# A change to a kernel

A Trainium2 kernel in raw Bass. Each change is traced through the code before it is run; then its result is given, and at the end why.

## The inputs

The reference program's inputs, by name, type and shape:

~~~text
L0_attn_x: float32 [16, 512, 256]
L0_attn_W_in: float32 [512, 256]
L0_attn_W_state: float32 [128, 256]
L0_attn_W_dt: float32 [128, 256]
L0_attn_b_dt: float32 [128]
L0_attn_A_log: float32 [128]
L0_attn_W_C: float32 [256, 128]
L0_attn_D: float32 [256]
L0_attn_W_out: float32 [256, 256]
L0_ffn_W_r: float32 [256, 256]
L0_ffn_W_k: float32 [256, 256]
L0_ffn_W_v: float32 [256, 256]
L0_ffn_mu_r: float32 [256]
L0_ffn_mu_k: float32 [256]
L0_c: float32 [16, 256]
L0_wmod: float32 [256, 1536]
~~~

## The kernel

This version passes the check below.

~~~python
from contextlib import ExitStack
import numpy as np
import concourse.bass as bass
from concourse import mybir
F32 = mybir.dt.float32
F32R = mybir.dt.float32r
ALU = mybir.AluOpType
ACT = mybir.ActivationFunctionType
P = 128
EPS = 1e-5
RATE_EPS = 1e-4
DT_MAX = 10.0
GATE_MIN = 0.25
def before(eng, sem, count):
    if not isinstance(count, int) or count > 0:
        eng.wait_ge(sem, count)
def adaln_block(nc, x_tok_d, x_ch_d, w_d, wmod_d, c_d, cols_d, ident_d, out_d):
    NB, T, C = x_tok_d.shape
    CH = C // P
    TT = T // P
    NS = P
    EXP_MAX = float(np.expm1(DT_MAX))
    with ExitStack() as ctx:
        def sb(name, shape, dt=F32):
            return ctx.enter_context(nc.sbuf_tensor(name, shape, dt))
        def sem(name):
            return ctx.enter_context(nc.semaphore(name))
        w_in = sb("w_in", [P, w_d.shape[1]])
        w_early = w_in[:, 0:CH * 3 * C].rearrange("p (c n) -> p c n", c=CH)
        w_late = w_in[:, CH * 3 * C:CH * 7 * C].rearrange("p (c n) -> p c n", c=CH)
        w_y = w_in[:, CH * 7 * C:]
        IN_U, DT_STATE, GATE = 0, C, C + 2 * NS
        MIX_K, MIX_R, MIX_V, OUT = 0, C, 2 * C, 3 * C
        wmod = sb("wmod", [P, CH, 6 * C])
        w_front = sb("w_front", [P, CH, 2 * NS])
        wf_hi = sb("wf_hi", [P, CH, 2 * NS + C], F32R)
        wf_lo = sb("wf_lo", [P, CH, 2 * NS + C], F32R)
        wl_hi = sb("wl_hi", [P, CH, 3 * C], F32R)
        wl_lo = sb("wl_lo", [P, CH, 3 * C], F32R)
        ident = sb("ident", [P, P])
        cols = sb("cols", [P, 8])
        c_sb = sb("c_sb", [P, CH * NB])
        c_silu = sb("c_silu", [P, CH * NB])
        mod = sb("mod", [P, 12, NB])
        gate_abs = sb("gate_abs", [P, CH, NB])
        gate_sgn = sb("gate_sgn", [P, CH, NB])
        rate = sb("rate", [P, 3])
        half_neg = sb("half_neg", [P, TT])
        eps = sb("eps", [P, TT])
        B_DT, A_LOG, D0, MU_R, MU_K = 0, 1, 2, 4, 6
        x_tok = sb("x_tok", [P, 2, TT, C])
        x_ch = sb("x_ch", [P, 2, CH, T])
        x1 = sb("x1", [P, 2, CH, T])
        stats1 = sb("stats1", [P, TT, 6])
        mv1 = sb("mv1", [P, 5, TT])
        rstd1 = sb("rstd1", [P, TT])
        xn1 = sb("xn1", [P, TT, C])
        stats2 = sb("stats2", [P, TT, 6])
        mv2 = sb("mv2", [P, 5, TT])
        rstd2 = sb("rstd2", [P, TT])
        xn2 = sb("xn2", [P, TT, C])
        h = sb("h", [P, 2, CH, T])
        h_hi = sb("h_hi", [P, CH, T], F32R)
        h_lo = sb("h_lo", [P, CH, T], F32R)
        dt_e = sb("dt_e", [P, T])
        dt_l = sb("dt_l", [P, T])
        decay = sb("decay", [P, T])
        drive = sb("drive", [P, T])
        state = sb("state", [P, T])
        silu = sb("silu", [P, CH, T])
        yg = sb("yg", [P, CH, T])
        z = sb("z", [P, CH, T])
        h2 = sb("h2", [P, CH, T + 1])
        h2_diff = sb("h2_diff", [P, CH, T])
        xr = sb("xr", [P, CH, T])
        xr_hi = sb("xr_hi", [P, CH, T], F32R)
        xr_lo = sb("xr_lo", [P, CH, T], F32R)
        xk = sb("xk", [P, CH, T])
        xk_hi = sb("xk_hi", [P, CH, T], F32R)
        xk_lo = sb("xk_lo", [P, CH, T], F32R)
        k_relu = sb("k_relu", [P, CH, T])
        k_act = sb("k_act", [P, CH, T])
        k_hi = sb("k_hi", [P, CH, T], F32R)
        k_lo = sb("k_lo", [P, CH, T], F32R)
        r_tanh = sb("r_tanh", [P, CH, T])
        r_gate = sb("r_gate", [P, CH, T])
        x2 = sb("x2", [P, CH, T])
        rv = sb("rv", [P, CH, T])
        slot = [ctx.enter_context(nc.psum_tensor(f"slot{i}", [P, CH, T], F32)) for i in range(4)]
        ps_front, ps_y = slot[0], slot[0]
        ps_gate, ps_o = slot[1], slot[1]
        ps_h2, ps_k = slot[2], slot[2]
        ps_x1 = slot[2][:].rearrange("p a b -> p (a b)").rearrange("p (t c) -> p t c", t=TT)
        ps_v, ps_h, ps_r = slot[3], slot[3], slot[3]
        s_wl, s_wy = sem("w_late_in"), sem("w_y_in")
        s_w, s_wmod, s_wmod2, s_cols, s_c, s_id = sem("w_in"), sem("wmod_first_in"), sem("wmod_rest_in"), sem("cols_in"), sem("c_in"), sem("ident_in")
        s_xt = [sem("x_tok_in0"), sem("x_tok_in1")]
        s_xc = [sem("x_ch_in0"), sem("x_ch_in1")]
        s_out = [sem("x2_out0"), sem("x2_out1")]
        mod1_ps, mod1_ok = sem("mod1_ps"), sem("mod1_ok")
        csilu_ok, mod_ps, mod_ok, front_ps, front_ok = sem("csilu_ok"), sem("mod_ps"), sem("mod_ok"), sem("front_ps"), sem("front_ok")
        mod_step, rate_step, rate_exp, rate_ln, rate_ok = sem("mod_step"), sem("rate_step"), sem("rate_exp"), sem("rate_ln"), sem("rate_ok")
        wl_hi_ok, wl_lo_ok = sem("wl_hi_ok"), sem("wl_lo_ok")
        wsplit_hi, wsplit_lo, consts_ok = sem("wsplit_hi"), sem("wsplit_lo"), sem("consts_ok")
        t1_ps, dt_ps, b_ps, g_ps, y_ps, o_ps = sem("t1_ps"), sem("dt_ps"), sem("b_ps"), sem("g_ps"), sem("y_ps"), sem("o_ps")
        t2_ps, t3_ps, k_ps, r_ps, v_ps = sem("t2_ps"), sem("t3_ps"), sem("k_ps"), sem("r_ps"), sem("v_ps")
        h_ok, hhi_ok, e_ok, l_ok, decay_ok, h2_ok = sem("h_ok"), sem("hhi_ok"), sem("e_ok"), sem("l_ok"), sem("decay_ok"), sem("h2_ok")
        silu_ok, relu_ok, tanh_ok, rgate_ok = sem("silu_ok"), sem("relu_ok"), sem("tanh_ok"), sem("rgate_ok")
        st1_ok, mv1_ok, xn1_ok, st2_ok, mv2_ok, xn2_ok = sem("st1_ok"), sem("mv1_ok"), sem("xn1_ok"), sem("st2_ok"), sem("mv2_ok"), sem("xn2_ok")
        halves1_ok, spread1_ok, halves2_ok, spread2_ok = sem("halves1_ok"), sem("spread1_ok"), sem("halves2_ok"), sem("spread2_ok")
        clip_ok, drive_ok, state_ok, yg_ok, z_ok, x1_ok = sem("clip_ok"), sem("drive_ok"), sem("state_ok"), sem("yg_ok"), sem("z_ok"), sem("x1_ok")
        xk_ok, xr_ok, rv_ok = sem("xk_ok"), sem("xr_ok"), sem("rv_ok")
        xkhi_ok, xklo_ok = sem("xkhi_ok"), sem("xklo_ok")
        xrhi_ok, xrlo_ok, khi_ok, klo_ok = sem("xrhi_ok"), sem("xrlo_ok"), sem("khi_ok"), sem("klo_ok")
        hlo_ok, diff_ok, kact_ok, x2_ok = sem("hlo_ok"), sem("diff_ok"), sem("kact_ok"), sem("x2_ok")
        var1_ok, rstd1_ok, var2_ok, rstd2_ok = sem("var1_ok"), sem("rstd1_ok"), sem("var2_ok"), sem("rstd2_ok")
        def col(j):
            return cols[:, j:j + 1]
        def mod_at(j, k):
            return mod[:, j, bass.ds(k, 1)]
        def number(m, r):
            return 2 * m + r
        def turn(m, r):
            return m + r // 2 + 1
        def schedule(eng, iteration):
            for k in range(3):
                iteration(0, k)
            with eng.Fori(1, NB // 2 - 2) as m:
                for r in (1, 2):
                    iteration(m, r)
            for k in range(NB - 3, NB + 2):
                iteration(0, k)
        def only(m, r, k):
            return isinstance(m, int) and 2 * m + r == k
        def runs(m, r, first, last):
            return not isinstance(m, int) or first <= 2 * m + r <= last
        block = ctx.enter_context(nc.Block())
        @block.sync
        def _(sp):
            sp.dma_start(x_tok[:, 0], x_tok_d[0].rearrange("(t p) c -> p t c", p=P)).then_inc(s_xt[0], 16)
            sp.dma_start(w_in[:, 0:CH * 3 * C], w_d[:, 0:CH * 3 * C]).then_inc(s_w, 16)
            wmod_cols = wmod_d.rearrange("(c p) n -> p c n", p=P)
            sp.dma_start(wmod[:, :, 0:2 * C], wmod_cols[:, :, 0:2 * C]).then_inc(s_wmod, 16)
            sp.dma_start(w_y, w_d[:, CH * 7 * C:]).then_inc(s_wy, 16)
            sp.dma_start(wmod[:, :, 2 * C:], wmod_cols[:, :, 2 * C:]).then_inc(s_wmod2, 16)
            sp.dma_start(x_tok[:, 1], x_tok_d[1].rearrange("(t p) c -> p t c", p=P)).then_inc(s_xt[1], 16)
            sp.dma_start(w_in[:, CH * 3 * C:CH * 7 * C], w_d[:, CH * 3 * C:CH * 7 * C]).then_inc(s_wl, 16)
            sp.dma_start(x_ch[:, 0], x_ch_d[0].rearrange("(c p) t -> p c t", p=P)).then_inc(s_xc[0], 16)
            def iteration(m, r):
                k = number(m, r)
                if runs(m, r, 0, NB - 3):
                    before(sp, xn1_ok, k + 1)
                    sp.dma_start(x_tok[:, r % 2], x_tok_d[bass.ds(k + 2, 1)].rearrange("b (t p) c -> p (b t) c", p=P)).then_inc(s_xt[r % 2], 16)
                if runs(m, r, 0, NB - 2):
                    q = (r + 1) % 2
                    before(sp, x1_ok, k)
                    sp.dma_start(x_ch[:, q], x_ch_d[bass.ds(k + 1, 1)].rearrange("b (c p) t -> p (b c) t", p=P)).then_inc(s_xc[q], 16)
                if runs(m, r, 2, NB + 1):
                    before(sp, x2_ok, k - 1)
                    sp.dma_start(out_d[bass.ds(k - 2, 1)].rearrange("b (c p) t -> p (b c) t", p=P), x2[:]).then_inc(s_out[r % 2], 16)
            schedule(sp, iteration)
            for q in range(2):
                sp.wait_ge(s_out[q], 16 * (NB // 2))
        @block.tensor
        def _(pe):
            def product(out, w, at, x):
                for d in range(CH):
                    for c in range(CH):
                        last = nc.tensor.matmul(out[:, d, :], w[:, c, at + d * P:at + (d + 1) * P], x[:, c, :],
                                                start=(c == 0), stop=(c == CH - 1))
                return last
            def split_product(outs, w_hi, w_lo, at, x_hi, x_lo, low_there=None, count=0):
                for w, x, first, final in ((w_hi, x_hi, True, False), (w_lo, x_hi, False, False), (w_hi, x_lo, False, True)):
                    if final and low_there is not None:
                        before(pe, low_there, count)
                    for d, out in enumerate(outs):
                        for c in range(CH):
                            last = nc.tensor.matmul(out, w[:, c, at + d * P:at + (d + 1) * P], x[:, c, :],
                                                    start=(first and c == 0), stop=(final and c == CH - 1))
                return last
            def modulation(first, n, out):
                for j in range(n):
                    for c in range(CH):
                        last = nc.tensor.matmul(out[:, j * NB:(j + 1) * NB], wmod[:, c, (first + j) * P:(first + j + 1) * P],
                                                c_silu[:, c * NB:(c + 1) * NB], start=(c == 0), stop=(c == CH - 1))
                return last
            pe.wait_ge(s_w, 16)
            for a in range(CH):
                for c in range(CH):
                    last = nc.tensor.matmul(slot[1][:, a, 0:2 * NS], w_early[:, c, IN_U + a * P:IN_U + (a + 1) * P], w_early[:, c, DT_STATE:DT_STATE + 2 * NS],
                                            start=(c == 0), stop=(c == CH - 1))
            last.then_inc(front_ps, 1)
            def to_channels(out, x):
                for c in range(CH):
                    for t in range(TT):
                        last = nc.tensor.transpose(out[:, c, t * P:(t + 1) * P], x[:, t, c * P:(c + 1) * P], ident[:])
                return last
            pe.wait_ge(s_id, 16)
            pe.wait_ge(xn1_ok, 1)
            to_channels(ps_h, xn1).then_inc(t1_ps, 1)
            pe.wait_ge(s_wmod, 16)
            pe.wait_ge(csilu_ok, 1)
            modulation(0, 4, slot[2][:, 0, :]).then_inc(mod1_ps, 1)
            def iteration(m, r):
                k = number(m, r)
                if runs(m, r, 0, NB - 1):
                    if only(m, r, 0):
                        pe.wait_ge(wsplit_lo, 2)
                    before(pe, hhi_ok, k + 1)
                    before(pe, yg_ok, k)
                    split_product([ps_front[:, 0, :]], wf_hi, wf_lo, 0, h_hi, h_lo, hlo_ok, k + 1).then_inc(dt_ps, 1)
                    split_product([ps_front[:, 1, :]], wf_hi, wf_lo, NS, h_hi, h_lo).then_inc(b_ps, 1)
                    before(pe, x1_ok, k)
                    split_product([ps_gate[:, d, :] for d in range(CH)], wf_hi, wf_lo, 2 * NS, h_hi, h_lo).then_inc(g_ps, 1)
                    if only(m, r, 0):
                        pe.wait_ge(s_wmod2, 16)
                        modulation(4, 8, slot[2][:, 1, :]).then_inc(mod_ps, 1)
                        pe.wait_ge(xn1_ok, 2)
                        pe.wait_ge(h_ok, 1)
                        to_channels(ps_h, xn1).then_inc(t1_ps, 1)
                        pe.wait_ge(s_wy, 16)
                    before(pe, state_ok, k + 1)
                    for d in range(CH):
                        last = nc.tensor.matmul(ps_y[:, d, :], w_y[:, d * P:(d + 1) * P], state[:], start=True, stop=True)
                    last.then_inc(y_ps, 1)
                if runs(m, r, 1, NB - 1):
                    before(pe, xn2_ok, k)
                    to_channels(ps_h2, xn2).then_inc(t3_ps, 1)
                if runs(m, r, 2, NB + 1):
                    before(pe, khi_ok, k - 1)
                    before(pe, tanh_ok, k - 1)
                    if runs(m, r, 2, NB):
                        split_product([ps_v[:, d, :] for d in range(CH)], wl_hi, wl_lo, MIX_V, k_hi, k_lo, klo_ok, k - 1).then_inc(v_ps, 1)
                    else:
                        product(ps_v, w_late, MIX_V, k_act).then_inc(v_ps, 1)
                if only(m, r, NB):
                    before(pe, xn2_ok, k)
                    to_channels(ps_h2, xn2).then_inc(t3_ps, 1)
                    before(pe, xk_ok, k)
                    product(ps_k, w_late, MIX_K, xk).then_inc(k_ps, 1)
                    before(pe, xr_ok, k)
                    before(pe, rv_ok, k - 1)
                    product(ps_r, w_late, MIX_R, xr).then_inc(r_ps, 1)
                if runs(m, r, 0, NB - 1):
                    if only(m, r, 0):
                        pe.wait_ge(s_wl, 16)
                    before(pe, z_ok, k + 1)
                    before(pe, silu_ok, k + 1)
                    product(ps_o, w_late, OUT, z).then_inc(o_ps, 1)
                if runs(m, r, 1, NB - 2):
                    before(pe, xn1_ok, k + 2)
                    before(pe, h_ok, k + 1)
                    before(pe, rv_ok, k - 1)
                    to_channels(ps_h, xn1).then_inc(t1_ps, 1)
                if runs(m, r, 1, NB - 1):
                    if only(m, r, 1):
                        pe.wait_ge(wl_lo_ok, 1)
                    before(pe, xkhi_ok, k)
                    split_product([ps_k[:, d, :] for d in range(CH)], wl_hi, wl_lo, MIX_K, xk_hi, xk_lo, xklo_ok, k).then_inc(k_ps, 1)
                if runs(m, r, 1, NB - 1):
                    before(pe, xrhi_ok, k)
                    before(pe, rv_ok, k - 1)
                    if runs(m, r, 1, NB - 2):
                        before(pe, h_ok, k + 2)
                    split_product([ps_r[:, d, :] for d in range(CH)], wl_hi, wl_lo, MIX_R, xr_hi, xr_lo, xrlo_ok, k).then_inc(r_ps, 1)
                if runs(m, r, 0, NB - 1):
                    before(pe, x1_ok, k + 1)
                    before(pe, relu_ok, k)
                    if only(m, r, 0):
                        pe.wait_ge(mod_ok, 1)
                    for t in range(TT):
                        for c in range(CH):
                            last = nc.tensor.transpose(ps_x1[:, t, c * P:(c + 1) * P], x1[:, r % 2, c, t * P:(t + 1) * P], ident[:])
                    last.then_inc(t2_ps, 1)
            schedule(pe, iteration)
        @block.scalar
        def _(act):
            act.dma_start(c_sb[:], c_d).then_inc(s_c, 16)
            act.dma_start(cols[:], cols_d).then_inc(s_cols, 16)
            act.dma_start(ident[:], ident_d).then_inc(s_id, 16)
            act.wait_ge(s_c, 16)
            nc.scalar.activation(c_silu[:], c_sb[:], ACT.Silu).then_inc(csilu_ok, 1)
            nc.scalar.preload_act_table_set("natural_log_exp_and_others")
            act.wait_ge(rate_step, 2)
            nc.scalar.activation(rate[:, 1:2], rate[:, 0:1], ACT.Exp, scale=-1.0).then_inc(rate_exp, 1)
            act.wait_ge(rate_exp, 1)
            nc.scalar.activation(rate[:, 2:3], rate[:, 1:2], ACT.Ln, bias=1.0).then_inc(rate_ln, 1)
            def h_evac(k, q):
                before(act, t1_ps, k + 1)
                before(act, z_ok, k - 1)
                for c in range(CH):
                    last = nc.scalar.activation(h[:, q, c, :], ps_h[:, c, :], ACT.Identity, bias=mod_at(c, k), scale=mod_at(2 + c, k))
                last.then_inc(h_ok, 1)
                before(act, h_ok, k + 1)
                before(act, g_ps, k)
                nc.scalar.copy(h_hi[:], h[:, q]).then_inc(hhi_ok, 1)
            act.wait_ge(mod1_ok, 1)
            h_evac(0, 0)
            def high_part(hi, x, there, used, done, k):
                before(act, there, k + 1)
                before(act, used, k)
                nc.scalar.copy(hi[:], x[:]).then_inc(done, 1)
            def iteration(m, r):
                k = number(m, r)
                if runs(m, r, 0, NB - 1):
                    nc.scalar.preload_act_table_set("natural_log_exp_and_others")
                    before(act, dt_ps, k + 1)
                    nc.scalar.activation(dt_e[:], ps_front[:, 0, :], ACT.Exp, bias=col(B_DT)).then_inc(e_ok, 1)
                    before(act, clip_ok, k + 1)
                    nc.scalar.activation(dt_l[:], dt_e[:], ACT.Ln, bias=1.0).then_inc(l_ok, 1)
                    before(act, l_ok, k + 1)
                    before(act, state_ok, k)
                    if only(m, r, 0):
                        act.wait_ge(rate_ok, 1)
                    nc.scalar.activation(decay[:], dt_l[:], ACT.Exp, scale=rate[:, 0:1]).then_inc(decay_ok, 1)
                nc.scalar.preload_act_table_set("silu_and_others")
                if runs(m, r, 0, NB - 1):
                    before(act, g_ps, k + 1)
                    before(act, yg_ok, k)
                    nc.scalar.activation(silu[:], ps_gate[:], ACT.Silu).then_inc(silu_ok, 1)
                if only(m, r, 0):
                    act.wait_ge(s_wl, 16)
                    nc.scalar.copy(wl_hi[:], w_late[:, :, 0:OUT]).then_inc(wl_hi_ok, 1)
                if runs(m, r, 2, NB + 1):
                    before(act, r_ps, k - 1)
                    nc.scalar.activation(r_tanh[:], ps_r[:], ACT.Tanh, scale=0.5).then_inc(tanh_ok, 1)
                    before(act, tanh_ok, k - 1)
                    before(act, rv_ok, k - 2)
                    for c in range(CH):
                        last = nc.scalar.activation(r_gate[:, c, :], r_tanh[:, c, :], ACT.Identity, bias=mod_at(10 + c, k - 2), scale=mod_at(10 + c, k - 2))
                    last.then_inc(rgate_ok, 1)
                if only(m, r, 1):
                    act.wait_ge(mod_ok, 1)
                if runs(m, r, 1, NB):
                    before(act, t3_ps, k)
                    before(act, xr_ok, k - 1)
                    for c in range(CH):
                        last = nc.scalar.activation(h2[:, c, 1:T + 1], ps_h2[:, c, :], ACT.Identity, bias=mod_at(6 + c, k - 1), scale=mod_at(8 + c, k - 1))
                    last.then_inc(h2_ok, 1)
                if runs(m, r, 1, NB - 1):
                    high_part(xk_hi, xk, xk_ok, k_ps, xkhi_ok, k - 1)
                    high_part(xr_hi, xr, xr_ok, r_ps, xrhi_ok, k - 1)
                if runs(m, r, 0, NB - 2):
                    h_evac(k + 1, (r + 1) % 2)
                if runs(m, r, 1, NB):
                    before(act, k_ps, k)
                    nc.scalar.activation(k_relu[:], ps_k[:], ACT.Relu).then_inc(relu_ok, 1)
                    before(act, relu_ok, k)
                    before(act, v_ps, k - 1)
                    before(act, klo_ok, k - 1)
                    if runs(m, r, 1, NB - 1):
                        nc.scalar.activation(k_hi[:], k_relu[:], ACT.Square)
                    nc.scalar.activation(k_act[:], k_relu[:], ACT.Square).then_inc(khi_ok, 1)
            schedule(act, iteration)
        @block.vector
        def _(dve):
            steps = [0]
            def chained(sem_, ins, count=None):
                steps[0] += 1
                ins.then_inc(sem_, 1)
                dve.wait_ge(sem_, steps[0])
            def statistics(x, st, st_ok):
                for t in range(TT):
                    last = nc.vector.bn_stats(st[:, t, :], x[:, t, :])
                last.then_inc(st_ok, 1)
            def mean_variance(st, mv, st_ok, halves_ok, spread_ok, mv_ok, k):
                before(dve, st_ok, k + 1)
                nc.vector.tensor_tensor(mv[:, 2, :], st[:, :, 1], st[:, :, 4], ALU.subtract)
                nc.vector.tensor_tensor(mv[:, 3, :], st[:, :, 2], st[:, :, 5], ALU.add).then_inc(halves_ok, 1)
                before(dve, halves_ok, k + 1)
                nc.vector.scalar_tensor_tensor(mv[:, 0, :], mv[:, 2, :], -0.5, st[:, :, 1], ALU.mult, ALU.add)
                nc.vector.scalar_tensor_tensor(mv[:, 4, :], mv[:, 2, :], 0.25, mv[:, 2, :], ALU.mult, ALU.mult).then_inc(spread_ok, 1)
                before(dve, spread_ok, k + 1)
                nc.vector.scalar_tensor_tensor(mv[:, 1, :], mv[:, 3, :], 1.0 / C, mv[:, 4, :], ALU.mult, ALU.add).then_inc(mv_ok, 1)
            def normalise(xn, x, mv, rstd, done):
                for t in range(TT):
                    last = nc.vector.tensor_scalar(xn[:, t, :], x[:, t, :], mv[:, 0, t:t + 1], rstd[:, t:t + 1], ALU.subtract, ALU.mult)
                last.then_inc(done, 1)
            def ln1_stats(k, q, n):
                before(dve, s_xt[q], 16 * n)
                statistics(x_tok[:, q], stats1, st1_ok)
                mean_variance(stats1, mv1, st1_ok, halves1_ok, spread1_ok, mv1_ok, k)
            def ln1_apply(k, q):
                before(dve, rstd1_ok, k + 1)
                before(dve, t1_ps, k)
                normalise(xn1, x_tok[:, q], mv1, rstd1, xn1_ok)
            nc.vector.memset(half_neg[:], -0.5)
            nc.vector.memset(eps[:], EPS)
            nc.vector.memset(h2[:, :, 0:1], 0.0).then_inc(consts_ok, 1)
            ln1_stats(0, 0, 1)
            dve.wait_ge(s_cols, 16)
            nc.vector.tensor_scalar(rate[:, 1:2], col(A_LOG), -1.0, None, ALU.mult).then_inc(rate_step, 1)
            dve.wait_ge(rate_step, 1)
            nc.vector.tensor_tensor(rate[:, 0:1], rate[:, 1:2], col(A_LOG), ALU.max).then_inc(rate_step, 1)
            ln1_apply(0, 0)
            dve.wait_ge(front_ps, 1)
            nc.vector.tensor_copy(w_front[:], slot[1][:, :, 0:2 * NS]).then_inc(front_ok, 1)
            dve.wait_ge(front_ok, 1)
            nc.vector.tensor_copy(wf_hi[:, :, 0:2 * NS], w_front[:])
            nc.vector.tensor_copy(wf_hi[:, :, 2 * NS:], w_early[:, :, GATE:GATE + C]).then_inc(wsplit_hi, 1)
            dve.wait_ge(wsplit_hi, 1)
            nc.vector.tensor_tensor(wf_lo[:, :, 0:2 * NS], w_front[:], wf_hi[:, :, 0:2 * NS].bitcast(F32), ALU.subtract).then_inc(wsplit_lo, 1)
            nc.vector.tensor_tensor(wf_lo[:, :, 2 * NS:], w_early[:, :, GATE:GATE + C], wf_hi[:, :, 2 * NS:].bitcast(F32), ALU.subtract).then_inc(wsplit_lo, 1)
            dve.wait_ge(mod1_ps, 1)
            chained(mod_step, nc.vector.tensor_copy(mod[:, 0:4, :], slot[2][:, 0, 0:4 * NB].rearrange("p (j b) -> p j b", b=NB)))
            nc.vector.tensor_scalar(mod[:, 2:4, :], mod[:, 2:4, :], 1.0, None, ALU.add).then_inc(mod1_ok, 1)
            dve.wait_ge(rate_ln, 1)
            nc.vector.tensor_scalar(rate[:, 0:1], col(A_LOG), 0.0, RATE_EPS, ALU.max, ALU.add).then_inc(rate_step, 1)
            dve.wait_ge(rate_step, 3)
            nc.vector.tensor_tensor(rate[:, 0:1], rate[:, 0:1], rate[:, 2:3], ALU.add).then_inc(rate_step, 1)
            dve.wait_ge(rate_step, 4)
            nc.vector.tensor_scalar(rate[:, 0:1], rate[:, 0:1], -1.0, None, ALU.mult).then_inc(rate_ok, 1)
            ln1_stats(1, 1, 1)
            def rest_of_modulation():
                dve.wait_ge(mod_ps, 1)
                chained(mod_step, nc.vector.tensor_copy(mod[:, 4:12, :], slot[2][:, 1, 0:8 * NB].rearrange("p (j b) -> p j b", b=NB)))
                chained(mod_step, nc.vector.tensor_scalar(mod[:, 8:10, :], mod[:, 8:10, :], 1.0, None, ALU.add))
                for j, scale in ((4, 1.0), (10, 0.5)):
                    g = mod[:, j:j + CH, :]
                    chained(mod_step, nc.vector.tensor_scalar(gate_abs[:], g, -1.0, None, ALU.mult))
                    chained(mod_step, nc.vector.tensor_tensor(gate_abs[:], gate_abs[:], g, ALU.max))
                    chained(mod_step, nc.vector.tensor_scalar(gate_abs[:], gate_abs[:], GATE_MIN, scale, ALU.max, ALU.mult))
                    chained(mod_step, nc.vector.tensor_scalar(gate_sgn[:], g, 0.0, 2.0, ALU.is_ge, ALU.mult))
                    chained(mod_step, nc.vector.tensor_scalar(gate_sgn[:], gate_sgn[:], -1.0, None, ALU.add))
                    chained(mod_step, nc.vector.tensor_tensor(g, gate_sgn[:], gate_abs[:], ALU.mult))
                nc.vector.sem_inc(mod_ok, 1)
            def low_part(lo, x, hi, there, used, done, k):
                before(dve, there, k + 1)
                before(dve, used, k)
                nc.vector.tensor_tensor(lo[:], x[:], hi[:].bitcast(F32), ALU.subtract).then_inc(done, 1)
            def mix(out, mu, done):
                for c in range(CH):
                    last = nc.vector.scalar_tensor_tensor(out[:, c, :], h2_diff[:, c, :], col(mu + c), h2[:, c, 0:T], ALU.mult, ALU.add)
                last.then_inc(done, 1)
            def iteration(m, r):
                k = number(m, r)
                p = r % 2
                front, middle, tail = runs(m, r, 0, NB - 1), runs(m, r, 1, NB), runs(m, r, 2, NB + 1)
                if middle:
                    before(dve, t2_ps, k)
                    statistics(ps_x1, stats2, st2_ok)
                if front:
                    before(dve, e_ok, k + 1)
                    nc.vector.tensor_scalar(dt_e[:], dt_e[:], EXP_MAX, None, ALU.min).then_inc(clip_ok, 1)
                if middle:
                    mean_variance(stats2, mv2, st2_ok, halves2_ok, spread2_ok, mv2_ok, k - 1)
                if front:
                    before(dve, decay_ok, k + 1)
                    before(dve, b_ps, k + 1)
                    nc.vector.scalar_tensor_tensor(drive[:], decay[:], 1.0, ps_front[:, 1, :], ALU.subtract, ALU.mult).then_inc(drive_ok, 1)
                    before(dve, drive_ok, k + 1)
                    before(dve, y_ps, k)
                    nc.vector.tensor_tensor_scan(state[:], decay[:], drive[:], 0.0, ALU.mult, ALU.subtract).then_inc(state_ok, 1)
                if only(m, r, 0):
                    ln1_apply(1, 1)
                if middle:
                    before(dve, rstd2_ok, k)
                    before(dve, t3_ps, k - 1)
                    normalise(xn2, ps_x1, mv2, rstd2, xn2_ok)
                if front:
                    before(dve, y_ps, k + 1)
                    before(dve, silu_ok, k + 1)
                    nc.vector.tensor_tensor(yg[:], silu[:], ps_y[:], ALU.mult).then_inc(yg_ok, 1)
                    before(dve, yg_ok, k + 1)
                    before(dve, o_ps, k)
                    before(dve, h_ok, k + 1)
                    for c in range(CH):
                        last = nc.vector.scalar_tensor_tensor(z[:, c, :], h[:, p, c, :], col(D0 + c), yg[:, c, :], ALU.mult, ALU.add)
                    last.then_inc(z_ok, 1)
                if only(m, r, 0):
                    rest_of_modulation()
                if runs(m, r, 1, NB - 2):
                    ln1_apply(k + 1, (r + 1) % 2)
                if tail:
                    before(dve, v_ps, k - 1)
                    before(dve, rgate_ok, k - 1)
                    before(dve, x2_ok, k - 2)
                    nc.vector.tensor_tensor(rv[:], r_gate[:], ps_v[:], ALU.mult).then_inc(rv_ok, 1)
                    if only(m, r, NB + 1):
                        before(dve, rv_ok, k - 1)
                        before(dve, s_out[(r + 1) % 2], 16 * turn(m, r - 3))
                        nc.vector.tensor_tensor(x2[:], x1[:, p], rv[:], ALU.add).then_inc(x2_ok, 1)
                if middle:
                    if only(m, r, NB):
                        before(dve, h2_ok, k)
                        nc.vector.tensor_tensor(h2_diff[:], h2[:, :, 1:T + 1], h2[:, :, 0:T], ALU.subtract).then_inc(diff_ok, 1)
                    before(dve, diff_ok, k)
                    before(dve, xkhi_ok, k - 1)
                    mix(xk, MU_K, xk_ok)
                if middle:
                    before(dve, xrlo_ok, k - 1)
                    mix(xr, MU_R, xr_ok)
                    if runs(m, r, 1, NB - 1):
                        low_part(xk_lo, xk, xk_hi, xkhi_ok, k_ps, xklo_ok, k - 1)
                if front:
                    before(dve, o_ps, k + 1)
                    before(dve, s_xc[p], 16 * turn(m, r))
                    before(dve, x2_ok, k - 1)
                    for c in range(CH):
                        last = nc.vector.scalar_tensor_tensor(x1[:, p, c, :], ps_o[:, c, :], mod_at(4 + c, k), x_ch[:, p, c, :], ALU.mult, ALU.add)
                    last.then_inc(x1_ok, 1)
                if runs(m, r, 0, NB - 3):
                    ln1_stats(k + 2, p, turn(m, r + 2))
            schedule(dve, iteration)
        @block.gpsimd
        def _(pool):
            def inv_std(mv, rstd, mv_ok, var_ok, rstd_ok, k):
                before(pool, mv_ok, k + 1)
                nc.gpsimd.tensor_tensor(rstd[:], mv[:, 1, :], eps[:], ALU.add).then_inc(var_ok, 1)
                before(pool, var_ok, k + 1)
                nc.gpsimd.tensor_tensor(rstd[:], rstd[:], half_neg[:], ALU.pow).then_inc(rstd_ok, 1)
            def low_part(lo, x, hi, there, used, done, k):
                before(pool, there, k + 1)
                before(pool, used, k)
                nc.gpsimd.tensor_tensor(lo[:], x, hi[:].bitcast(F32), ALU.subtract).then_inc(done, 1)
            pool.wait_ge(consts_ok, 1)
            inv_std(mv1, rstd1, mv1_ok, var1_ok, rstd1_ok, 0)
            low_part(h_lo, h[:, 0], h_hi, hhi_ok, g_ps, hlo_ok, 0)
            def iteration(m, r):
                k = number(m, r)
                p = r % 2
                if runs(m, r, 0, NB - 2):
                    inv_std(mv1, rstd1, mv1_ok, var1_ok, rstd1_ok, k + 1)
                if runs(m, r, 1, NB):
                    inv_std(mv2, rstd2, mv2_ok, var2_ok, rstd2_ok, k - 1)
                if runs(m, r, 1, NB - 1):
                    before(pool, h2_ok, k)
                    before(pool, xr_ok, k - 1)
                    nc.gpsimd.tensor_tensor(h2_diff[:], h2[:, :, 1:T + 1], h2[:, :, 0:T], ALU.subtract).then_inc(diff_ok, 1)
                if runs(m, r, 2, NB):
                    before(pool, rv_ok, k - 1)
                    before(pool, s_out[(r + 1) % 2], 16 * turn(m, r - 3))
                    nc.gpsimd.tensor_tensor(x2[:], x1[:, p], rv[:], ALU.add).then_inc(x2_ok, 1)
                if runs(m, r, 1, NB - 1):
                    low_part(xr_lo, xr[:], xr_hi, xrhi_ok, r_ps, xrlo_ok, k - 1)
                if runs(m, r, 0, NB - 2):
                    low_part(h_lo, h[:, (r + 1) % 2], h_hi, hhi_ok, g_ps, hlo_ok, k + 1)
                if only(m, r, 0):
                    pool.wait_ge(wl_hi_ok, 1)
                    nc.gpsimd.tensor_tensor(wl_lo[:], w_late[:, :, 0:OUT], wl_hi[:].bitcast(F32), ALU.subtract).then_inc(wl_lo_ok, 1)
                if runs(m, r, 1, NB - 1):
                    low_part(k_lo, k_act[:], k_hi, khi_ok, v_ps, klo_ok, k - 1)
            schedule(pool, iteration)
def kernel(**inputs):
    import concourse.bacc as bacc
    from concourse.bass_utils import run_bass_kernel_spmd
    a = {name.replace("L0_", "").replace("attn_", "").replace("ffn_", ""): np.asarray(v) for name, v in inputs.items()}
    C = a["x"].shape[2]
    def halves(w):
        return w.reshape(-1, P, w.shape[1]).transpose(1, 0, 2).reshape(P, -1)
    x = np.ascontiguousarray(a["x"])
    arrays = {
        "x_tok": x,
        "x_ch": np.ascontiguousarray(x.transpose(0, 2, 1)),
        "weights": np.ascontiguousarray(np.concatenate([
            halves(np.concatenate([a["W_in"][:C], a["W_dt"].T, a["W_state"].T, a["W_in"][C:].T], axis=1)),
            halves(np.concatenate([a["W_k"].T, a["W_r"].T, a["W_v"].T, a["W_out"].T], axis=1)),
            halves(a["W_C"].T),
        ], axis=1)),
        "wmod": np.ascontiguousarray(a["wmod"]),
        "c": np.ascontiguousarray(halves(a["c"].T)),
        "cols": np.ascontiguousarray(np.stack([a["b_dt"], a["A_log"], *(v.reshape(-1, P)[i] for v in (a["D"], a["mu_r"], a["mu_k"])
                                                                        for i in range(2))], axis=1)),
        "ident": np.eye(P, dtype=np.float32),
    }
    arrays = {f"{name}_in": v for name, v in arrays.items()}
    nc = bacc.Bacc("TRN2", target_bir_lowering=False, num_devices=1)
    aps = [nc.dram_tensor(name, v.shape, F32, kind="ExternalInput").ap() for name, v in arrays.items()]
    out = nc.dram_tensor("x2_out", arrays["x_ch_in"].shape, F32, kind="ExternalOutput").ap()
    adaln_block(nc, *aps, out)
    got = run_bass_kernel_spmd(nc, [arrays], core_ids=[0]).results[0]["x2_out"]
    return np.ascontiguousarray(got.transpose(0, 2, 1))
~~~

## The check

Each version is built for the chip and then run in the instruction-level simulator with its race detector on. The run must end, and the outputs must be finite and agree with the reference within bounds. A version can fail by a data race, a semaphore race, a deadlock, NaN or inf, wrong values, a read of memory that it has not written, or a refusal by the build. The simulator fills memory that was never written with NaN and refuses most reads of bytes that still belong to an earlier tile.

## Change 1, to the kernel above

~~~diff
--- before.py
+++ after.py
@@ -4,6 +4,7 @@
 from concourse import mybir
 F32 = mybir.dt.float32
 F32R = mybir.dt.float32r
+BF16 = mybir.dt.bfloat16
 ALU = mybir.AluOpType
 ACT = mybir.ActivationFunctionType
 P = 128
@@ -46,6 +47,7 @@
         gate_sgn = sb("gate_sgn", [P, CH, NB])
         rate = sb("rate", [P, 3])
         half_neg = sb("half_neg", [P, TT])
+        zeros = sb("zeros", [P, T], BF16)
         eps = sb("eps", [P, TT])
         B_DT, A_LOG, D0, MU_R, MU_K = 0, 1, 2, 4, 6
         x_tok = sb("x_tok", [P, 2, TT, C])
@@ -112,6 +114,8 @@
         xk_ok, xr_ok, rv_ok = sem("xk_ok"), sem("xr_ok"), sem("rv_ok")
         xkhi_ok, xklo_ok = sem("xkhi_ok"), sem("xklo_ok")
         xrhi_ok, xrlo_ok, khi_ok, klo_ok = sem("xrhi_ok"), sem("xrlo_ok"), sem("khi_ok"), sem("klo_ok")
+        h2_half_ok, xk_half_ok, v_half_ps, rv_half_ok, x2_half_ok = sem("h2_half_ok"), sem("xk_half_ok"), sem("v_half_ps"), sem("rv_half_ok"), sem("x2_half_ok")
+        zeros_ok = sem("zeros_ok")
         hlo_ok, diff_ok, kact_ok, x2_ok = sem("hlo_ok"), sem("diff_ok"), sem("kact_ok"), sem("x2_ok")
         var1_ok, rstd1_ok, var2_ok, rstd2_ok = sem("var1_ok"), sem("rstd1_ok"), sem("var2_ok"), sem("rstd2_ok")
         def col(j):
@@ -155,12 +159,16 @@
                     q = (r + 1) % 2
                     before(sp, x1_ok, k)
                     sp.dma_start(x_ch[:, q], x_ch_d[bass.ds(k + 1, 1)].rearrange("b (c p) t -> p (b c) t", p=P)).then_inc(s_xc[q], 16)
-                if runs(m, r, 2, NB + 1):
+                if only(m, r, NB + 1):
+                    for c in range(CH):
+                        sp.wait_ge(x2_half_ok, c + 1)
+                        sp.dma_start(out_d[k - 2, c * P:(c + 1) * P], x2[:, c]).then_inc(s_out[r % 2], 16)
+                elif runs(m, r, 2, NB + 1):
                     before(sp, x2_ok, k - 1)
                     sp.dma_start(out_d[bass.ds(k - 2, 1)].rearrange("b (c p) t -> p (b c) t", p=P), x2[:]).then_inc(s_out[r % 2], 16)
             schedule(sp, iteration)
-            for q in range(2):
-                sp.wait_ge(s_out[q], 16 * (NB // 2))
+            sp.wait_ge(s_out[0], 16 * (NB // 2))
+            sp.wait_ge(s_out[1], 16 * (NB // 2 + 1))
         @block.tensor
         def _(pe):
             def product(out, w, at, x):
@@ -184,6 +192,11 @@
                         last = nc.tensor.matmul(out[:, j * NB:(j + 1) * NB], wmod[:, c, (first + j) * P:(first + j + 1) * P],
                                                 c_silu[:, c * NB:(c + 1) * NB], start=(c == 0), stop=(c == CH - 1))
                 return last
+            def keep_warm(out, n):
+                for _ in range(n):
+                    nc.tensor.matmul(out, zeros[:, 0:P], zeros[:], start=True, stop=True)
+            pe.wait_ge(zeros_ok, 1)
+            keep_warm(slot[0][:, 0, :], 16)
             pe.wait_ge(s_w, 16)
             for a in range(CH):
                 for c in range(CH):
@@ -195,52 +208,76 @@
                     for t in range(TT):
                         last = nc.tensor.transpose(out[:, c, t * P:(t + 1) * P], x[:, t, c * P:(c + 1) * P], ident[:])
                 return last
+            def x1_to_tokens(k, p):
+                before(pe, x1_ok, k + 1)
+                before(pe, relu_ok, k)
+                if isinstance(k, int) and k == 0:
+                    pe.wait_ge(mod_ok, 1)
+                for t in range(TT):
+                    for c in range(CH):
+                        last = nc.tensor.transpose(ps_x1[:, t, c * P:(c + 1) * P], x1[:, p, c, t * P:(t + 1) * P], ident[:])
+                last.then_inc(t2_ps, 1)
+            pe.wait_ge(s_wmod, 16)
+            pe.wait_ge(csilu_ok, 1)
+            modulation(0, 4, slot[2][:, 0, :]).then_inc(mod1_ps, 1)
             pe.wait_ge(s_id, 16)
             pe.wait_ge(xn1_ok, 1)
             to_channels(ps_h, xn1).then_inc(t1_ps, 1)
-            pe.wait_ge(s_wmod, 16)
-            pe.wait_ge(csilu_ok, 1)
-            modulation(0, 4, slot[2][:, 0, :]).then_inc(mod1_ps, 1)
+            keep_warm(slot[0][:, 0, :], 6)
             def iteration(m, r):
                 k = number(m, r)
                 if runs(m, r, 0, NB - 1):
                     if only(m, r, 0):
-                        pe.wait_ge(wsplit_lo, 2)
+                        pe.wait_ge(wsplit_lo, 1)
                     before(pe, hhi_ok, k + 1)
                     before(pe, yg_ok, k)
                     split_product([ps_front[:, 0, :]], wf_hi, wf_lo, 0, h_hi, h_lo, hlo_ok, k + 1).then_inc(dt_ps, 1)
                     split_product([ps_front[:, 1, :]], wf_hi, wf_lo, NS, h_hi, h_lo).then_inc(b_ps, 1)
+                    if only(m, r, 0):
+                        pe.wait_ge(wsplit_lo, 2)
+                    if only(m, r, 1):
+                        x1_to_tokens(0, 0)
                     before(pe, x1_ok, k)
                     split_product([ps_gate[:, d, :] for d in range(CH)], wf_hi, wf_lo, 2 * NS, h_hi, h_lo).then_inc(g_ps, 1)
                     if only(m, r, 0):
-                        pe.wait_ge(s_wmod2, 16)
-                        modulation(4, 8, slot[2][:, 1, :]).then_inc(mod_ps, 1)
-                        pe.wait_ge(xn1_ok, 2)
-                        pe.wait_ge(h_ok, 1)
-                        to_channels(ps_h, xn1).then_inc(t1_ps, 1)
                         pe.wait_ge(s_wy, 16)
                     before(pe, state_ok, k + 1)
                     for d in range(CH):
                         last = nc.tensor.matmul(ps_y[:, d, :], w_y[:, d * P:(d + 1) * P], state[:], start=True, stop=True)
                     last.then_inc(y_ps, 1)
+                    if only(m, r, 0):
+                        pe.wait_ge(xn1_ok, 2)
+                        pe.wait_ge(h_ok, 1)
+                        to_channels(ps_h, xn1).then_inc(t1_ps, 1)
+                        pe.wait_ge(s_wmod2, 16)
+                        modulation(4, 8, slot[2][:, 1, :]).then_inc(mod_ps, 1)
                 if runs(m, r, 1, NB - 1):
                     before(pe, xn2_ok, k)
                     to_channels(ps_h2, xn2).then_inc(t3_ps, 1)
                 if runs(m, r, 2, NB + 1):
                     before(pe, khi_ok, k - 1)
                     before(pe, tanh_ok, k - 1)
-                    if runs(m, r, 2, NB):
+                    if only(m, r, NB + 1):
+                        for d in range(CH):
+                            for c in range(CH):
+                                last = nc.tensor.matmul(ps_v[:, d, :], w_late[:, c, MIX_V + d * P:MIX_V + (d + 1) * P], k_act[:, c, :],
+                                                        start=(c == 0), stop=(c == CH - 1))
+                            last.then_inc(v_half_ps, 1)
+                    else:
                         split_product([ps_v[:, d, :] for d in range(CH)], wl_hi, wl_lo, MIX_V, k_hi, k_lo, klo_ok, k - 1).then_inc(v_ps, 1)
-                    else:
-                        product(ps_v, w_late, MIX_V, k_act).then_inc(v_ps, 1)
                 if only(m, r, NB):
                     before(pe, xn2_ok, k)
                     to_channels(ps_h2, xn2).then_inc(t3_ps, 1)
-                    before(pe, xk_ok, k)
-                    product(ps_k, w_late, MIX_K, xk).then_inc(k_ps, 1)
-                    before(pe, xr_ok, k)
+                    keep_warm(slot[0][:, 0, :], 12)
+                    for c in range(CH):
+                        pe.wait_ge(xk_half_ok, c + 1)
+                        for d in range(CH):
+                            last = nc.tensor.matmul(ps_k[:, d, :], w_late[:, c, MIX_K + d * P:MIX_K + (d + 1) * P], xk[:, c, :],
+                                                    start=(c == 0), stop=(c == CH - 1))
+                    last.then_inc(k_ps, 1)
+                    before(pe, xrhi_ok, k)
                     before(pe, rv_ok, k - 1)
-                    product(ps_r, w_late, MIX_R, xr).then_inc(r_ps, 1)
+                    split_product([ps_r[:, d, :] for d in range(CH)], wl_hi, wl_lo, MIX_R, xr_hi, xr_lo, xrlo_ok, k).then_inc(r_ps, 1)
                 if runs(m, r, 0, NB - 1):
                     if only(m, r, 0):
                         pe.wait_ge(s_wl, 16)
@@ -263,15 +300,8 @@
                     if runs(m, r, 1, NB - 2):
                         before(pe, h_ok, k + 2)
                     split_product([ps_r[:, d, :] for d in range(CH)], wl_hi, wl_lo, MIX_R, xr_hi, xr_lo, xrlo_ok, k).then_inc(r_ps, 1)
-                if runs(m, r, 0, NB - 1):
-                    before(pe, x1_ok, k + 1)
-                    before(pe, relu_ok, k)
-                    if only(m, r, 0):
-                        pe.wait_ge(mod_ok, 1)
-                    for t in range(TT):
-                        for c in range(CH):
-                            last = nc.tensor.transpose(ps_x1[:, t, c * P:(c + 1) * P], x1[:, r % 2, c, t * P:(t + 1) * P], ident[:])
-                    last.then_inc(t2_ps, 1)
+                if runs(m, r, 1, NB - 1):
+                    x1_to_tokens(k, r % 2)
             schedule(pe, iteration)
         @block.scalar
         def _(act):
@@ -313,8 +343,8 @@
                     if only(m, r, 0):
                         act.wait_ge(rate_ok, 1)
                     nc.scalar.activation(decay[:], dt_l[:], ACT.Exp, scale=rate[:, 0:1]).then_inc(decay_ok, 1)
-                nc.scalar.preload_act_table_set("silu_and_others")
                 if runs(m, r, 0, NB - 1):
+                    nc.scalar.preload_act_table_set("silu_and_others")
                     before(act, g_ps, k + 1)
                     before(act, yg_ok, k)
                     nc.scalar.activation(silu[:], ps_gate[:], ACT.Silu).then_inc(silu_ok, 1)
@@ -336,9 +366,13 @@
                     before(act, xr_ok, k - 1)
                     for c in range(CH):
                         last = nc.scalar.activation(h2[:, c, 1:T + 1], ps_h2[:, c, :], ACT.Identity, bias=mod_at(6 + c, k - 1), scale=mod_at(8 + c, k - 1))
-                    last.then_inc(h2_ok, 1)
+                        if only(m, r, NB):
+                            last.then_inc(h2_half_ok, 1)
+                    if not only(m, r, NB):
+                        last.then_inc(h2_ok, 1)
                 if runs(m, r, 1, NB - 1):
                     high_part(xk_hi, xk, xk_ok, k_ps, xkhi_ok, k - 1)
+                if runs(m, r, 1, NB):
                     high_part(xr_hi, xr, xr_ok, r_ps, xrhi_ok, k - 1)
                 if runs(m, r, 0, NB - 2):
                     h_evac(k + 1, (r + 1) % 2)
@@ -395,21 +429,23 @@
             ln1_apply(0, 0)
             dve.wait_ge(front_ps, 1)
             nc.vector.tensor_copy(w_front[:], slot[1][:, :, 0:2 * NS]).then_inc(front_ok, 1)
+            dve.wait_ge(mod1_ps, 1)
+            chained(mod_step, nc.vector.tensor_copy(mod[:, 0:4, :], slot[2][:, 0, 0:4 * NB].rearrange("p (j b) -> p j b", b=NB)))
+            nc.vector.tensor_scalar(mod[:, 2:4, :], mod[:, 2:4, :], 1.0, None, ALU.add).then_inc(mod1_ok, 1)
             dve.wait_ge(front_ok, 1)
             nc.vector.tensor_copy(wf_hi[:, :, 0:2 * NS], w_front[:])
             nc.vector.tensor_copy(wf_hi[:, :, 2 * NS:], w_early[:, :, GATE:GATE + C]).then_inc(wsplit_hi, 1)
             dve.wait_ge(wsplit_hi, 1)
             nc.vector.tensor_tensor(wf_lo[:, :, 0:2 * NS], w_front[:], wf_hi[:, :, 0:2 * NS].bitcast(F32), ALU.subtract).then_inc(wsplit_lo, 1)
             nc.vector.tensor_tensor(wf_lo[:, :, 2 * NS:], w_early[:, :, GATE:GATE + C], wf_hi[:, :, 2 * NS:].bitcast(F32), ALU.subtract).then_inc(wsplit_lo, 1)
-            dve.wait_ge(mod1_ps, 1)
-            chained(mod_step, nc.vector.tensor_copy(mod[:, 0:4, :], slot[2][:, 0, 0:4 * NB].rearrange("p (j b) -> p j b", b=NB)))
-            nc.vector.tensor_scalar(mod[:, 2:4, :], mod[:, 2:4, :], 1.0, None, ALU.add).then_inc(mod1_ok, 1)
             dve.wait_ge(rate_ln, 1)
             nc.vector.tensor_scalar(rate[:, 0:1], col(A_LOG), 0.0, RATE_EPS, ALU.max, ALU.add).then_inc(rate_step, 1)
             dve.wait_ge(rate_step, 3)
             nc.vector.tensor_tensor(rate[:, 0:1], rate[:, 0:1], rate[:, 2:3], ALU.add).then_inc(rate_step, 1)
             dve.wait_ge(rate_step, 4)
             nc.vector.tensor_scalar(rate[:, 0:1], rate[:, 0:1], -1.0, None, ALU.mult).then_inc(rate_ok, 1)
+            dve.wait_ge(hhi_ok, 1)
+            nc.vector.tensor_tensor(h_lo[:], h[:, 0], h_hi[:].bitcast(F32), ALU.subtract).then_inc(hlo_ok, 1)
             ln1_stats(1, 1, 1)
             def rest_of_modulation():
                 dve.wait_ge(mod_ps, 1)
@@ -471,26 +507,35 @@
                     rest_of_modulation()
                 if runs(m, r, 1, NB - 2):
                     ln1_apply(k + 1, (r + 1) % 2)
-                if tail:
+                if only(m, r, NB + 1):
+                    before(dve, rgate_ok, k - 1)
+                    before(dve, s_out[(r + 1) % 2], 16 * turn(m, r - 3))
+                    for c in range(CH):
+                        dve.wait_ge(v_half_ps, c + 1)
+                        nc.vector.tensor_tensor(rv[:, c], r_gate[:, c], ps_v[:, c], ALU.mult).then_inc(rv_half_ok, 1)
+                        dve.wait_ge(rv_half_ok, c + 1)
+                        nc.vector.tensor_tensor(x2[:, c], x1[:, p, c], rv[:, c], ALU.add).then_inc(x2_half_ok, 1)
+                elif tail:
                     before(dve, v_ps, k - 1)
                     before(dve, rgate_ok, k - 1)
                     before(dve, x2_ok, k - 2)
                     nc.vector.tensor_tensor(rv[:], r_gate[:], ps_v[:], ALU.mult).then_inc(rv_ok, 1)
-                    if only(m, r, NB + 1):
-                        before(dve, rv_ok, k - 1)
-                        before(dve, s_out[(r + 1) % 2], 16 * turn(m, r - 3))
-                        nc.vector.tensor_tensor(x2[:], x1[:, p], rv[:], ALU.add).then_inc(x2_ok, 1)
-                if middle:
-                    if only(m, r, NB):
-                        before(dve, h2_ok, k)
-                        nc.vector.tensor_tensor(h2_diff[:], h2[:, :, 1:T + 1], h2[:, :, 0:T], ALU.subtract).then_inc(diff_ok, 1)
+                if only(m, r, NB):
+                    for c in range(CH):
+                        dve.wait_ge(h2_half_ok, c + 1)
+                        nc.vector.tensor_tensor(h2_diff[:, c], h2[:, c, 1:T + 1], h2[:, c, 0:T], ALU.subtract).then_inc(diff_ok, 1)
+                        before(dve, diff_ok, k + c)
+                        nc.vector.scalar_tensor_tensor(xk[:, c, :], h2_diff[:, c, :], col(MU_K + c), h2[:, c, 0:T], ALU.mult, ALU.add).then_inc(xk_half_ok, 1)
+                elif middle:
                     before(dve, diff_ok, k)
                     before(dve, xkhi_ok, k - 1)
                     mix(xk, MU_K, xk_ok)
                 if middle:
                     before(dve, xrlo_ok, k - 1)
                     mix(xr, MU_R, xr_ok)
-                    if runs(m, r, 1, NB - 1):
+                    if only(m, r, NB):
+                        low_part(xr_lo, xr, xr_hi, xrhi_ok, r_ps, xrlo_ok, k - 1)
+                    else:
                         low_part(xk_lo, xk, xk_hi, xkhi_ok, k_ps, xklo_ok, k - 1)
                 if front:
                     before(dve, o_ps, k + 1)
@@ -513,9 +558,9 @@
                 before(pool, there, k + 1)
                 before(pool, used, k)
                 nc.gpsimd.tensor_tensor(lo[:], x, hi[:].bitcast(F32), ALU.subtract).then_inc(done, 1)
+            nc.gpsimd.memset(zeros[:], 0.0).then_inc(zeros_ok, 1)
             pool.wait_ge(consts_ok, 1)
             inv_std(mv1, rstd1, mv1_ok, var1_ok, rstd1_ok, 0)
-            low_part(h_lo, h[:, 0], h_hi, hhi_ok, g_ps, hlo_ok, 0)
             def iteration(m, r):
                 k = number(m, r)
                 p = r % 2
~~~

### Trace

1. Hunks in order.
 - New `zeros` [P,T] BF16; new semaphores `h2_half_ok`, `xk_half_ok`, `v_half_ps`, `rv_half_ok`, `x2_half_ok`, `zeros_ok`.
 - SP: the last store is split in two; the final `s_out[1]` wait becomes `16 * (NB // 2 + 1)`.
 - PE: `keep_warm` into `slot[0][:, 0, :]` at three places; first modulation before the first transposes; `wsplit_lo` waited as 1 then 2; `x1_to_tokens` as a helper, item 0 moved into iteration 1; second transposes and modulation moved after `ps_y`; at k=NB the `ps_k` product runs c-outer and `ps_r` is split; at NB+1 `ps_v` signals per d.
 - ACT: silu table preload only in front iterations; `h2` signalled per half at NB; `xr_hi` also at NB.
 - DVE: mod1 earlier; first `h_lo` moved here from Pool; per-half tails at NB and NB+1.
 - Pool: memset of `zeros`; first `h_lo` removed.

2. Shapes. `split_product` opens a group for d=0, then one for d=1, and returns to d=0 with start=False. The Trainium skill's PSUM page says that a second first_mm in one bank makes the first group overwrite. The passing code needs d=0 and d=1 in different banks, so T=512 and each slot is two banks, CH=2, C=256. The SBUF sum is about 185 KiB, and `zeros` adds 1 KiB; space is no issue.

3. Does `keep_warm` read or overwrite anything live? Pool writes `zeros`, PE does `pe.wait_ge(zeros_ok, 1)`. bf16 operands with fp32 PSUM output are legal, 512 columns is one bank. The first two bursts precede any use of slot 0 by others. At k=NB, PE has passed `before(pe, z_ok, k + 1)` of iteration NB-1, so z_ok=NB, after the last read of `ps_y` and of `ps_front`. Closed.

4. Startup. mod1 needs `s_wmod` and `csilu_ok`, neither dependent on DVE. DVE waits mod1_ps and then front_ok, which its own copy gave. PE needs wsplit_lo≥1 for `wf_*[.., 0:2*NS]`; the first increment follows both wf_hi copies through wsplit_hi, and the gate product waits for 2. Both increments are DVE's, in its strict FIFO.

5. Do two engines on `hlo_ok` race? DVE increments to 1 after `hhi_ok` 1. Pool's first is item 1, with `used` g_ps≥1; PE signals g_ps 1 only after waiting hlo_ok≥1. The chain orders them.

6. Iteration 0 on PE: y waits state_ok 1; xn1_ok 2 comes from DVE's `ln1_apply(1, 1)` right after the scan, needing t1_ps 1 and rstd1_ok 2, both available. mod_ps follows; DVE reaches `rest_of_modulation` after z, which needs y_ps only. Then o, x1_ok 1. No cycle.

7. Iteration 1: `x1_to_tokens(0, 0)` waits x1_ok 1 and mod_ok 1, so slot 2 is free of modulation readers. DVE's `t2_ps` 1 wait opens iteration 1 and is met before the gate product. PE's earlier waits there, hhi_ok 2, hlo_ok 2, yg_ok 1, come from iteration 0 work. t2_ps totals 1 plus NB-1. A middle trip k=4 calls `x1_to_tokens(4, 0)` with relu_ok≥4, as before.

8. Iteration NB, DVE and ACT. ACT writes `h2[:, 0]` from `ps_h2[:, 0, :]` and increments h2_half_ok to 1, then does c=1 from `ps_h2[:, 1, :]` for 2. DVE, c=0: waits h2_half_ok≥1, diff_ok becomes NB, writes `xk[:, 0, :]`, xk_half_ok becomes 1. Was the dropped `before(dve, xkhi_ok, k - 1)` needed? DVE's `low_part(xk_lo...)` of iteration NB-1 already waited xkhi_ok≥NB-1. Harmless.

9. Iteration NB, PE:
 `for c in range(CH): pe.wait_ge(xk_half_ok, c + 1)`, then `for d in range(CH)` a matmul into `ps_k[:, d, :]`. For c=0 the wait is for 1, and the matmuls write `ps_k[:, 0, :]` and `ps_k[:, 1, :]`. `ps_h2, ps_k = slot[2], slot[2]`, so the second write hits the bank that held `ps_h2[:, 1, :]`.
 Who guarantees ACT has read that bank? xk_half_ok=1 descends only from h2_half_ok≥1, that is from ACT's first activation. ACT's second read of the bank is followed only by h2_half_ok=2, which DVE waits in its c=1 trip, after the increment PE needs. Between the t3 transposes and this matmul PE has only `keep_warm`, which waits for nothing. The old code waited xk_ok NB, behind the whole h2.
 So the PE write of slot 2, second bank, is unordered with ACT's read of it. The PSUM page calls a same bank × quadrant overlap of two engines a PSUM_COLLISION, and a read after the write would return products in place of the transposed rows.
 Could timing hide it? ACT's second activation may well finish during DVE's two operations, but no semaphore says so; a detector working by ordering flags it anyway.

10. The rest of NB: diff_ok reaches NB+1 before the xr mix. `xr_lo` on DVE waits xrhi_ok NB and r_ps NB-1; its xrlo_ok increment follows Pool's last, which DVE waited as xrlo_ok≥NB-1. PE's split `ps_r` waits xrhi_ok NB and xrlo_ok NB. Sound.

11. NB+1: v_half_ps is given per d, and DVE reads bank 0 while PE writes bank 1, which are separate banks. `rv` reuse is covered by the `s_out[0]` wait for 16·NB/2, which follows Pool's x2_ok NB-1. Final `s_out[1]`: NB/2-1 whole stores plus two halves give NB/2+1, matching the wait. ACT keeps the silu set loaded from NB-1, as no later preload replaces it.

12. Weighing: everything else closes. The one fault is the c-outer `ps_k` product at k=NB, whose d=1 write needs both halves of `ps_h2` read but waits for only one. No ordering exists on any schedule, so the forecast is a data race reported on slot 2; wrong values would come only if the timing turned bad, and a build refusal is not indicated.

Verdict before the run: it fails with a data race (chance of passing: 6 in 100).

### Result

The version failed with a data race.

~~~text
PsumBankConflict: PSUM bank conflict (core 0): PE WRITE(slot2) and the earlier Activation READ(slot2) both use PSUM bank 5, partitions 0-31, and nothing orders them: the earlier instruction is Activation instruction #271 and engine PE is only synchronized with Activation instructions through #270.
Prior Instruction I-1563 : ACT Activation out=[dt.float32@h2_set+514:[[1026, 128], [1, 512]]] in=[dt.float32@slot2_set+512:[[1024, 128], [1, 512]], dt.float32@mod_set+127:[[192, 128], [1, 1]], dt.float32@mod_set+159:[[192, 128], [1, 1]], 0] func=ActivationFunctionType.Identity  update:S[h2_half_ok]++1
Current Instruction I-1081 :  PE Matmult out=[dt.float32@slot2_set+512:[[1024, 128], [1, 512]]] in=[dt.float32@xk_set:[[1024, 128], [1, 512]], dt.float32@w_in_set+1664:[[3840, 128], [1, 128]]] start_tensor_calc=True stop_tensor_calc=False tile_size=(128, 128) tile_position=(0, 0) 
~~~

## Trying a fix

Step 9 found it: PE's write to `slot2_set+512`, bank 5, is the c=0, d=1 product; Activation #271 is the second `h2` half, and `xk_half_ok` 1 carries only #270. The write needs `h2_half_ok` 2; waiting per `d` keeps the c-outer order.

~~~diff
--- before.py
+++ after.py
@@ -273,4 +273,5 @@
                         pe.wait_ge(xk_half_ok, c + 1)
                         for d in range(CH):
+                            pe.wait_ge(h2_half_ok, d + 1)
                             last = nc.tensor.matmul(ps_k[:, d, :], w_late[:, c, MIX_K + d * P:MIX_K + (d + 1) * P], xk[:, c, :],
                                                     start=(c == 0), stop=(c == CH - 1))
~~~

ACT increments `h2_half_ok` once per bank read, so PE's wait for `d + 1` puts each `ps_k[:, d, :]` write behind the read of its own bank. ACT needs only `t3_ps` NB, already given, so no cycle appears. The wait for 1 is safe against the second increment, which ACT makes after the first. The remaining risk is a fault in the later tail at NB or NB+1 that this stop hid; recounting those waits shows none. Chance of passing: 90 in 100.

The patched version passed the check.

The pass confirms that the missing order was ACT's second `ps_h2` read, and shows no hidden second fault; the patched version was not run on a chip. It cures: each c=0 write waits for its own bank's read, and the d=1 write gives up only the faulty overlap. The waits in the c=1 trip add nothing. "ACT needs only `t3_ps` NB" is false: `before(act, xr_ok, k - 1)` and the earlier tanh waits precede `h2`, though they too are met.

## Why change 1 failed

The deciding rule, from the Trainium skill's PSUM page and the message, is that two engines on one bank and quadrant must be ordered. Before the change, `before(pe, xk_ok, k)` stood behind DVE's `before(dve, h2_ok, k)`, given after both reads. A run on a chip could go wrong: an overlap raises PSUM_COLLISION and can corrupt the read, and an early write replaces unread rows. Whether the timing on a chip ever permits either was not tested.

The trace in hindsight. Step 9 decided it, and the race came on the bank and the pair of accesses that it predicted.

Step 6 is false where it says of z, "which needs y_ps only": `yg` before it also waits `before(dve, silu_ok, k + 1)`, hence g_ps 1, and z waits h_ok 1. Its conclusion of no cycle stands, since those come earlier on PE and ACT.

The count in step 11 holds: with NB=16 (the mod row of 192 is 12·16), the final `s_out[1]` wait is for 9 stores, 7 whole and 2 halves. The patched version's pass agrees with the conclusions of the steps that closed.

To carry over. When a whole-tile wait is split into halves, check each consumer's writes against the half its wait covers: a contraction loop put outermost writes every output bank on its first trip, so each write into a shared PSUM slot must be ordered after the earlier reads of its own bank in the same quadrants.
